# A change to a kernel

A Trainium2 kernel in raw Bass. Each change is traced through the code before it is run; then its result is given, and at the end why.

## The inputs

From the reference program:

~~~python
kernel_name = 'mk_conv_seq_d2_conv_nchw256_e588f0'
~~~

The reference program's inputs, by name, type and shape:

~~~text
x: float32 [8, 256, 128, 128]
L0_conv_pw1_w: float32 [256, 256]
L0_conv_pw1_b: float32 [256]
L0_conv_fc1_w: float32 [512, 256]
L0_conv_fc1_b: float32 [512]
L0_conv_fc2_w: float32 [256, 512]
L0_conv_fc2_b: float32 [256]
L0_conv_off_w: float32 [6, 256]
L0_conv_off_b: float32 [6]
L0_conv_dw3: float32 [256, 1, 3, 3]
L0_conv_dw5: float32 [256, 1, 5, 5]
L0_conv_dw7: float32 [256, 1, 7, 7]
L0_conv_pw_w: float32 [256, 768]
L0_conv_pw_b: float32 [256]
L1_conv_w_in: float32 [16, 256]
L1_conv_w_out: float32 [256, 16]
~~~

## The kernel

This version passes the check below. Parts that the changes do not touch are left out, as marked.

~~~python
from contextlib import ExitStack
import numpy as np
import concourse.bass as bass
from concourse import mybir
F32 = mybir.dt.float32
F16 = mybir.dt.float16
ALU = mybir.AluOpType
ACT = mybir.ActivationFunctionType
AX = mybir.AxisListType
P = 128
B, C = 8, 256
KH = C // P
PIX = P * P
ROWS = 4
CHUNK = ROWS * P
NCH = P // ROWS
XSLOTS = 4
PAD = 3
YP = P + 2 * PAD
TAP_ROWS = [(0, 3), (-1, 3), (1, 3), (-2, 2), (2, 2), (-3, 1), (3, 1)]
TSLOTS = sum(k for _, k in TAP_ROWS)
TCOLS = TSLOTS * P
PERIOD = 8
VCH = 4
BL = 32
HALF = NCH // 2
CR = 4
NV = P // VCH
HID = 2 * C
M = 16
NBINS = 180
OUT3 = 3 * P
OHU = 16
NOH = P // OHU
PW_SCALE = 64.0
PW1_SCALE = 8.0
# ... lines 37 to 42 stand in the diff
        def sb(name, shape, dt=F32):
            return ctx.enter_context(nc.sbuf_tensor(name, shape, dt))
        def sem(name):
            return ctx.enter_context(nc.semaphore(name))
        names = ["w1T", "b1col", "fc1b", "fc2bB", "offT", "offbB", "pwT", "pwb", "winT",
                 "dft_fwd", "dft_c", "dft_s", "dft_ns", "inv_cs", "inv_nsc", "inv_c", "inv_ns",
                 "ident", "lower", "theta", "gain_lo", "gain_d", "high16", "band", "istap", "binrow", "centers"]
        k = {}
        for name in names:
            src = t[name]
            k[name] = sb("k_" + name, list(src.shape), F16 if name == "band" else F32)
        bias_hl = sb("bias_hl", [BL + 1, CHUNK], F16)
        w1h = sb("w1h", [P, KH, C], F16)
        w1l = sb("w1l", [P, KH, C], F16)
        ones16 = sb("ones16", [P, P], F16)
        ones = sb("ones", [P, P])
        wo16 = sb("wo16", [3 * M, C], F16)
        wol = sb("wol", [3 * M, C], F16)
        zeros16 = sb("zeros16", [1, NBINS], F16)
        arena = sb("arena", [P, 2 * P * YP], F16)
        hT = [arena[:, i * P * YP:(i + 1) * P * YP].rearrange("p (c y) -> p c y", y=YP) for i in range(2)]
        work2 = sb("work2", [P, 2 * 2 * TCOLS + 4 * OUT3 * 2], F16)
        gst0 = 4 * TCOLS
        gst = [work2[:, gst0 + 2 * OUT3 * s:gst0 + 2 * OUT3 * (s + 1)].bitcast(F32) for s in range(4)]
        MP = M * P
        f1 = work2[:, 0:4 * MP].bitcast(F32).rearrange("p (m c) -> p m c", m=M)
        mag_a = work2[:, 0:2 * MP].bitcast(F32)
        mag_b = work2[:, 2 * MP:4 * MP].bitcast(F32)
        gn = work2[:, 0:8 * P].bitcast(F32).rearrange("p (i u) -> p i u", i=4)
        bins = work2[0:1, 4 * MP:4 * MP + 14 * (NBINS + 2)].bitcast(F32).rearrange("p (i b) -> p i b", i=7)
        b1row = work2[0:BL + 1, 0:2 * CHUNK].bitcast(F32)
        b1h = work2[0:BL + 1, 2 * CHUNK:3 * CHUNK]
        woT = work2[0:3 * M, 3 * CHUNK:3 * CHUNK + 2 * C].bitcast(F32)
        G = ROWS * OUT3
# ... lines 77 to 85 left out
        assert t3 >= 2 * G and CR == 4
        FC = 2 * KH * HID
        fc1T = work3[:, 4 * MP:4 * MP + FC].bitcast(F32).rearrange("p (h o) -> p h o", h=KH)
        fc2T = work3[:, 4 * MP + FC:4 * MP + 2 * FC].bitcast(F32).rearrange("p (h o) -> p h o", h=HID // P)
        work5 = sb("work5", [P, 2 * OHU * NBINS], F16)
        onehot = [work5[:, i * OHU * NBINS:(i + 1) * OHU * NBINS].rearrange("p (u b) -> p u b", u=OHU) for i in range(2)]
        at = [0]
        def temp(*shape):
            size = int(np.prod(shape))
            a = work5[:, at[0]:at[0] + 2 * size].bitcast(F32)
            at[0] += 2 * size
            return a.rearrange("p (a b) -> p a b", a=shape[0]) if len(shape) == 2 else a
        hidb, g2b, pwm = temp(HID // P, P), temp(KH, P), temp(3, C)
        z, zm, gt, eq, zd = temp(C), temp(C), temp(C), temp(C), temp(P)
        assert at[0] <= 2 * OHU * NBINS
# ... lines 101 to 106 left out
        vbase = [sb(f"vbase{i}", [P, VCH, TSLOTS, PERIOD]) for i in range(2)]
        vsum = sb("vsum", [P, VCH, TSLOTS, PERIOD])
        vhl = [[sb(f"v{'hl'[h]}{i}", [P, VCH, TSLOTS, PERIOD], F16) for h in range(2)] for i in range(2)]
# ... lines 110 to 112 left out
        xs = sb("xs", [P, KH, NCH])
        relu_hi = sb("relu_hi", [P, NCH])
        xsum = sb("xsum", [P, KH])
        gap = sb("gap", [P, KH])
        hid_raw = sb("hid_raw", [P, HID // P])
        hid = sb("hid", [P, HID // P])
# ... lines 119 to 124 left out
        off = sb("off", [P, 6])
        offt = sb("offt", [P, 6])
        th = sb("th", [P, 6])
        s1p = sb("s1p", [P, 3])
        rs = sb("rs", [P, 3])
        rq = sb("rq", [P, 3])
        R = sb("R", [P, TSLOTS])
        shifts = sb("shifts", [P, TSLOTS, PERIOD])
        sc = sb("sc", [P, 3])
# ... lines 134 to 143 left out
        ps = [ctx.enter_context(nc.psum_tensor(f"ps{i}", [P, 512], F32)) for i in range(8)]
        g_dram = nc.dram_tensor("conv_out", [P, P, OUT3], F32, kind="Internal").ap()
        y_dram = nc.dram_tensor("block_out", [KH, P, PIX], F32, kind="Internal").ap()
# ... lines 147 to 151 left out
        xh_done = sem("xh_done")
# ... lines 153 to 155 left out
        fc_pe, fc_act, fc_dve = sem("fc_pe"), sem("fc_act"), sem("fc_dve")
# ... lines 157 to 181 left out
        VS = 3 * NV
# ... lines 183 to 329 left out
        def _(pool):
# ... lines 331 to 336 left out
            def phase_a(n):
# ... lines 338 to 340 left out
                with pool.Fori(0, NCH) as c:
                    for h in range(2):
                        if h == 0:
                            pool.wait_ge(hi_done, n * NCH + (c + 1))
                        else:
                            pool.wait_ge(lo_done, n * NCH + (c + 1 + C2))
                        pool.sem_inc(passed["pool"], 1)
                        pool.wait_ge(sum_step, n * SS + c * 2 + (1 + h))
                        PL.tensor_tensor(relu_lo[:, :].rearrange("p (y c) -> p y c", y=ROWS),
                                         relu_lo[:, :].rearrange("p (y c) -> p y c", y=ROWS),
                                         hT[h][:, :, bass.ds(c * ROWS + PAD, ROWS)].rearrange("p c y -> p y c"), ALU.add)\
                            .then_inc(sum_step, 1)
            def load_taps(n, c, i):
                pool.wait_ge(v_step, n * VS + c * 6 + (3 * i + 1))
                pool.sem_inc(passed["pool"], 1)
                pool.dma_start(vbase[i][:], t["taps"][:, bass.ds((c * 2 + i) * VCH, VCH), :, :]).then_inc(v_in[i], 16)
            def split_taps(n, c, i, more=True):
                step = n * VS + c * 6 + 3 * i
                if more:
                    load_taps(n, c + i, 1 - i)
                pool.wait_ge(v_in[i], n * (16 * NV // 2) + c * 16 + 16)
                pool.wait_ge(v_step, step + CS)
                pool.sem_inc(passed["pool"], 1)
                PL.tensor_tensor(vsum[:], vbase[i][:], shifts[:].unsqueeze(1).to_broadcast([P, VCH, TSLOTS, PERIOD]),
                                 ALU.add).then_inc(v_step, 1)
                pool.wait_ge(t_ready, n * P + c * (2 * VCH) + (i * VCH + CV - VCH))
                pool.wait_ge(v_step, step + CS + 1)
                pool.sem_inc(passed["pool"], 1)
                PL.tensor_copy(vhl[i][0][:], vsum[:]).then_inc(v_step, 1)
                pool.wait_ge(v_step, step + CS + 2)
                PL.tensor_tensor(vhl[i][1][:], vsum[:], vhl[i][0][:], ALU.subtract).then_inc(v_step, 1)
            def add_block(n, j, s):
                pool.wait_ge(mix_out, (n - 1) * NCH + j * 4 + (s + 1 + C2))
                pool.wait_ge(x_in[s], n * XI + j * 16 + (XI1 + 16))
# ... lines 375 to 381 stand in the diff
                with pool.Fori(0, J4 - 1) as j:
                    for i in range(2):
                        split_taps(n, j * 2 + (i + 1), 0)
                        split_taps(n, j * 2 + (i + 1), 1)
                        if mix:
                            add_block(n, j, 2 * i)
                            add_block(n, j, 2 * i + 1)
                split_taps(n, NV // 2 - 1, 0)
                split_taps(n, NV // 2 - 1, 1, more=False)
                if mix:
                    for s in range(4):
                        add_block(n, J4 - 1, s)
            def phase_d(n):
                with pool.Fori(0, J4) as j:
                    for s in range(4):
                        pool.wait_ge(gh_done, n * NCH + j * 4 + (s + 1))
                        PL.tensor_tensor(glo[s % 2], gl[s % 2], gh[s % 2], ALU.subtract).then_inc(glo_done, 1)
            phase_a(0)
            phase_c(0, False)
            phase_d(0)
            with pool.Fori(1, B) as n:
                phase_a(n)
                phase_c(n, True)
                phase_d(n)
            with pool.Fori(0, J4) as j:
                for s in range(4):
                    add_block(B, j, s)
        @block.scalar
        def _(act):
            S = nc.scalar
            for s in range(4):
                act.sem_inc(g_out[s], 16)
            for s in range(2):
                act.sem_inc(y_out[s], 16)
            act.sem_inc(ha_out, C2)
            act.sem_inc(conv_out, CR)
            act.sem_inc(mix_out, C2)
            act.wait_ge(consts_in, 16 * (len(names) + 2))
            S.copy(wo16[:, :], woT).then_inc(setup, 1)
            act.wait_ge(setup, SETUP)
            def flat(ap):
                return ap.rearrange("p m c -> p (m c)")
            def high_input(n, j, s):
                act.wait_ge(x_in[s], n * XI + j * 16 + 16)
                for h in range(KH):
                    ins = S.activation(xh[s % 2][:, h, :], xr[s][:, h, :], ACT.Identity,
                                       accum_out=xs[:, h, bass.ds(j * 4 + s, 1)])
                ins.then_inc(xh_done, 1)
            def relu_chunk(n, j, s):
                g = s % 2
                act.wait_ge(ha_ready, n * NCH + j * 4 + (s + 1))
                act.wait_ge(ha_out, n * NCH + j * 4 + (s + 1))
                S.activation(relu_out[:, g, :], ps[g][:, :], ACT.Relu, bias=k["b1col"][:, 1:2], scale=1.0 / PW1_SCALE,
                             accum_out=relu_hi[:, bass.ds(j * 4 + s, 1)]).then_inc(ha_out, 1)
                act.wait_ge(hb_ready, n * NCH + j * 4 + (s + 1 + CX))
                S.activation(
                    hT[0][:, :, bass.ds((j * 4 + s) * ROWS + PAD, ROWS)].rearrange("p c y -> p y c"),
                    ps[2 + g][:, :].rearrange("p (y c) -> p y c", y=ROWS), ACT.Relu).then_inc(hi_done, 1)
            def phase_a(n):
                with act.Fori(0, J4 - 1) as j:
                    for s in range(4):
                        relu_chunk(n, j, s)
                        high_input(n, j + (s + 2) // 4, (s + 2) % 4)
                for s in range(4):
                    relu_chunk(n, J4 - 1, s)
# ... lines 447 to 453 stand in the diff
                S.activation(th[:, 3:6], offt[:, 3:6], ACT.Tanh).then_inc(fc_act, 1)
            def mix_group(n, j, g):
                act.wait_ge(mix_ready, (n - 1) * NCH + j * 4 + (g + 1))
                act.wait_ge(y_out[g % 2], (n - 1) * YI + j * 32 + (YI // 2 + 16 * (g // 2 + 1)))
                for h in range(KH):
                    ins = S.copy(yst[g % 2][:, h, :], ps[4 + 2 * (g % 2) + h][:, :])
                ins.then_inc(mix_out, 1)
            def phase_c(n, mix):
                with act.Fori(0, J4) as j:
                    for g in range(4):
                        for s in range(4):
                            act.wait_ge(conv_ready, n * P + j * 16 + (4 * g + s + 1 + CR))
                            act.wait_ge(g_out[s], n * (16 * P // 4) + j * 64 + 16 * (g + 1))
                            S.copy(gst[s], ps[s][:, 0:OUT3]).then_inc(conv_out, 1)
                        if mix:
                            mix_group(n, j, g)
            def phase_d(n):
                act.wait_ge(g_early, n * 16 + 16)
                act.sem_inc(passed["act"], 1)
                with act.Fori(0, J4) as j:
                    for s in range(4):
                        g = s % 2
                        act.wait_ge(g_in[g], n * (16 * NCH // 2) + j * 32 + 16 * (s // 2 + 1))
                        act.wait_ge(pw_ready, n * NCH + j * 4 + (s + 1))
                        S.copy(gh[g], gl[g]).then_inc(gh_done, 1)
                        act.wait_ge(x_in[s], n * XI + j * 16 + (2 * XI1 + 16))
                        for h in range(KH):
                            S.activation(xr[s][:, h, :], xr[s][:, h, :], ACT.Identity,
                                         bias=k["pwb"][:, h:h + 1]).then_inc(xb_done, 1)
            def phase_e1(n):
                for g in range(0, 8, 2):
                    act.wait_ge(l_pe, n * LP + (g + 1))
                    S.copy(flat(f1[:, 2 * g:2 * g + 2, :]), ps[g % 4][:, :]).then_inc(l_act, 1)
                for g in range(4):
                    act.wait_ge(l_pe, n * LP + (9 + 2 * g))
                    S.copy(flat(f2[:, 0, 4 * g:4 * g + 4, :]), ps[4 + g % 2][:, :]).then_inc(l_act, 1)
            def magnitudes(n):
                act.wait_ge(l_act, n * LA + 8)
                act.wait_ge(l_pe, n * LP + 16)
                S.activation(mag_a, flat(f2[:, 0, :, :]), ACT.Square).then_inc(l_act, 1)
                act.wait_ge(l_dve, n * LD + 10)
                S.activation(mag_b, mag_a, ACT.Sqrt).then_inc(l_act, 1)
            def columns_back(n, g):
                act.wait_ge(l_pe, n * LP + (19 + g))
                S.copy(flat(f1[:, 2 * g:2 * g + 2, :]), ps[g % 4][:, :]).then_inc(l_act, 1)
            def rows_back(n):
                for g in range(4):
                    act.wait_ge(l_pe, n * LP + (27 + g))
                    S.copy(flat(enh_hl[:, 0, 4 * g:4 * g + 4, :]), ps[4 + g % 3][:, :]).then_inc(l_act, 1)
            high_input(0, 0, 0)
            high_input(0, 0, 1)
            phase_a(0)
            phase_b(0)
            phase_c(0, False)
            phase_d(0)
            phase_e1(0)
            with act.Fori(1, B) as n:
                high_input(n, 0, 0)
# ... lines 512 to 520 stand in the diff
                phase_d(n)
                phase_e1(n)
            magnitudes(B - 1)
            for g in range(8):
                columns_back(B - 1, g)
            rows_back(B - 1)
            with act.Fori(0, J4) as j:
                for g in range(4):
                    mix_group(B, j, g)
        @block.vector
        def _(dve):
            V = nc.vector
            dve.sem_inc(x_used, CX)
            dve.sem_inc(lo_done, C2)
            dve.sem_inc(t_ready, CV)
            dve.sem_inc(xp_out, C2)
            V.memset(ones[:, :], 1.0).then_inc(setup, 1)
            V.memset(ones16[:, :], 1.0).then_inc(setup, 1)
            V.memset(zeros16[:, :], 0.0).then_inc(setup, 1)
            V.memset(hp[:, :], 0.0).then_inc(setup, 1)
            V.memset(bias_hl[:, :], 0.0).then_inc(setup, 1)
            dve.wait_ge(setup, SETUP - 7)
            V.tensor_scalar(b1h, b1row, PW1_SCALE, None, ALU.mult).then_inc(setup, 1)
            V.tensor_scalar(w1h[:, :, :], k["w1T"][:], PW1_SCALE, None, ALU.mult).then_inc(setup, 1)
            dve.wait_ge(setup, SETUP - 5)
            V.tensor_copy(bias_hl[0:1, :], b1h[0:1, :]).then_inc(setup, 1)
            V.scalar_tensor_tensor(out=bias_hl[BL:BL + 1, :], in0=b1row[BL:BL + 1, :], scalar=PW1_SCALE,
                                   in1=b1h[BL:BL + 1, :], op0=ALU.mult, op1=ALU.subtract).then_inc(setup, 1)
            V.scalar_tensor_tensor(out=w1l[:, :, :], in0=k["w1T"][:], scalar=PW1_SCALE, in1=w1h[:, :, :],
                                   op0=ALU.mult, op1=ALU.subtract).then_inc(setup, 1)
            V.tensor_copy(wol[0:2 * M, :], wo16[0:2 * M, :]).then_inc(setup, 1)
            V.tensor_tensor(wol[2 * M:3 * M, :], woT[2 * M:3 * M, :], wo16[2 * M:3 * M, :], ALU.subtract)\
                .then_inc(setup, 1)
            def flat(ap):
# ... lines 555 to 561 left out
            def low_input(n, j, s):
                dve.wait_ge(xh_done, n * NCH + j * 4 + (s + 1))
# ... lines 564 to 584 left out
                        if i % 2 == 0:
                            histogram_piece(n - 1, jj, i // 2)
                        chunk(n, jj, i)
                for c in range(NCH // 2, NCH):
                    chunk(n, c // 8, c % 8, more=c < NCH - 2)
                    if c == HALF:
                        histogram_out(n - 1)
                    if c == HALF + 2:
                        smooth(n - 1)
                    if c == HALF + 3:
                        find_peaks(n - 1)
                    if c == HALF + 4:
                        candidates(n - 1)
                    if c == HALF + 5:
                        take_largest(n - 1, 0)
                    if c == HALF + 6:
                        take_largest(n - 1, 1)
                    if c == HALF + 7:
                        single_peak(n - 1)
                    if c == HALF + 10:
                        near_peak(n - 1, 0)
                    if c == HALF + 11:
                        near_peak(n - 1, 1)
                    if c == HALF + 12:
                        gain_map(n - 1)
                    if c >= HALF + 12:
                        apply_gain(n - 1, c - HALF - 12)
            def phase_b(n):
                steps = [0]
                def step(ins):
                    steps[0] += 1
                    ins.then_inc(fc_dve, 1)
                def fc(ins):
                    step(ins)
# ... lines 619 to 655 stand in the diff
                fc(V.tensor_reduce(zc[:, :], zd, AX.X, ALU.add))
                fc(V.tensor_scalar(gt, zm, zc[:, 0:1], None, ALU.is_gt))
                fc(V.tensor_scalar(eq, zm, zc[:, 0:1], None, ALU.is_equal))
                fc(V.tensor_tensor(eq, eq, k["lower"][:], ALU.mult))
# ... lines 660 to 668 stand in the diff
            def phase_c(n):
                dve.sem_inc(passed["dve"], 1)
                with dve.Fori(0, NV // 2) as c:
                    for i in range(2):
                        dve.wait_ge(v_step, n * VS + c * 6 + (3 * i + CS + 3))
                        for ci in range(VCH):
                            u = ci % CR
                            dve.wait_ge(conv_ready, n * P + c * (2 * VCH) + (i * VCH + ci + 1))
                            for h in range(2):
                                ins = V.tensor_tensor(
                                    toep[u][h].rearrange("p (t a r) -> p t a r", t=TSLOTS, r=PERIOD),
                                    vhl[i][h][:, ci, :, :].unsqueeze(2).to_broadcast([P, TSLOTS, P // PERIOD, PERIOD]),
                                    k["band"][:].rearrange("p (a r) -> p a r", r=PERIOD).unsqueeze(1)
                                    .to_broadcast([P, TSLOTS, P // PERIOD, PERIOD]), ALU.mult)
                            ins.then_inc(t_ready, 1)
            def phase_d(n):
                def block_sum(j, s):
                    g = s % 2
                    dve.wait_ge(pw_ready, n * NCH + j * 4 + (s + 1 + C2))
                    dve.wait_ge(xb_done, n * (KH * NCH) + j * 8 + KH * (s + 1))
                    dve.wait_ge(y_out[g], n * YI + j * 32 + 16 * (s // 2 + 1))
                    dve.wait_ge(xp_ready, n * NCH + j * 4 + (s + 1))
                    for h in range(KH):
                        ins = V.scalar_tensor_tensor(out=yst[g][:, h, :], in0=ps[2 * g + h][:, :], scalar=1.0 / (PW1_SCALE * PW_SCALE),
                                                     in1=xr[s][:, h, :], op0=ALU.mult, op1=ALU.add)
                    ins.then_inc(x_used, 1)
                def project_out(j, s):
                    dve.wait_ge(xp_ready, n * NCH + j * 4 + (s + 1 + C2))
                    V.tensor_copy(xproj[:, :, bass.ds((j * 4 + s) * ROWS, ROWS)].rearrange("p m y -> p y m"),
                                  ps[4 + s % 2][:, 0:ROWS * M].rearrange("p (y m) -> p y m", y=ROWS)).then_inc(xp_out, 1)
                block_sum(0, 0)
                with dve.Fori(0, J4 - 1) as j:
                    for s in range(4):
                        block_sum(j + (s + 1) // 4, (s + 1) % 4)
# ... lines 703 to 722 left out
            def magnitudes(n):
# ... lines 724 to 726 left out
                link(n, V.tensor_tensor(mag_b, flat(f2[:, 1, :, :]), flat(f2[:, 1, :, :]), ALU.mult))
                dve.wait_ge(l_act, n * LA + 9)
                link(n, V.tensor_tensor(mag_a, mag_a, mag_b, ALU.add))
                dve.wait_ge(l_act, n * LA + 10)
                link(n, V.tensor_reduce(mag[:, :], mag_b.rearrange("p (m u) -> p u m", m=M), AX.X, ALU.add))
                link(n, V.tensor_tensor(magm[:, :], mag[:, :], k["high16"][:], ALU.mult))
# ... lines 733 to 743 left out
            def smooth(n):
                dve.wait_ge(l_pe, n * LP + 17)
                link(n, V.tensor_copy(hp[:, 1:NBINS + 1], ps[5][0:1, 0:NBINS]))
                link(n, V.tensor_scalar(a_, hp[:, 0:N], 0.25, None, ALU.mult))
                link(n, V.scalar_tensor_tensor(out=b_, in0=hp[:, 1:N + 1], scalar=0.5, in1=a_, op0=ALU.mult, op1=ALU.add))
                link(n, V.scalar_tensor_tensor(out=es, in0=hp[:, 2:N + 2], scalar=0.25, in1=b_, op0=ALU.mult, op1=ALU.add))
                link(n, V.tensor_copy(e[:, 0:1], e[:, N:N + 1]))
                link(n, V.tensor_copy(e[:, N + 1:N + 2], e[:, 1:2]))
            def find_peaks(n):
                link(n, V.tensor_reduce(pc[:, 0:1], es, AX.X, ALU.add))
                link(n, V.tensor_scalar(pc[:, 1:2], pc[:, 0:1], 1.0 / N, None, ALU.mult))
# ... lines 755 to 757 left out
                link(n, V.tensor_tensor(p1, p1, a_, ALU.mult))
                link(n, V.tensor_tensor(p1, p1, b_, ALU.mult))
            def candidates(n):
                link(n, V.tensor_reduce(pc[:, 2:3], p1, AX.X, ALU.add))
                link(n, V.tensor_scalar(pc[:, 3:4], pc[:, 2:3], 0.5, None, ALU.is_lt))
                link(n, V.tensor_scalar(p1, p1, pc[:, 3:4], None, ALU.max))
                link(n, V.tensor_scalar(a_, p1, 1.0, BIG, ALU.subtract, ALU.mult))
                link(n, V.tensor_tensor(b_, p1, es, ALU.mult))
                link(n, V.tensor_tensor(msk, b_, a_, ALU.add))
            def take_largest(n, i):
                link(n, V.tensor_reduce(pc[:, 4 + i:5 + i], msk, AX.X, ALU.max))
                link(n, V.tensor_scalar(a_, msk, pc[:, 4 + i:5 + i], None, ALU.is_equal))
                link(n, V.scalar_tensor_tensor(out=key, in0=a_, scalar=-1000.0, in1=k["binrow"][:], op0=ALU.mult, op1=ALU.add))
                link(n, V.tensor_reduce(pc[:, 6 + i:7 + i], key, AX.X, ALU.min))
                link(n, V.tensor_scalar(oh1, key, pc[:, 6 + i:7 + i], None, ALU.is_equal))
                link(n, V.tensor_tensor(b_, oh1, k["centers"][:], ALU.mult))
                link(n, V.tensor_reduce(pc[:, 8 + i:9 + i], b_, AX.X, ALU.add))
                if i == 0:
                    link(n, V.scalar_tensor_tensor(out=msk, in0=oh1, scalar=-2.0 * BIG, in1=msk, op0=ALU.mult, op1=ALU.add))
            def single_peak(n):
                link(n, V.tensor_scalar(pc[:, 10:11], pc[:, 2:3], 1.5, None, ALU.is_gt))
                link(n, V.tensor_scalar(pc[:, 11:12], pc[:, 10:11], -1.0, 1.0, ALU.mult, ALU.add))
                link(n, V.tensor_tensor(pc[:, 12:13], pc[:, 8:9], pc[:, 11:12], ALU.mult))
                link(n, V.scalar_tensor_tensor(out=pc[:, 9:10], in0=pc[:, 9:10], scalar=pc[:, 10:11], in1=pc[:, 12:13],
                                               op0=ALU.mult, op1=ALU.add))
                assert done[0] == 51, done
            def near_peak(n, i):
# ... lines 785 to 788 left out
                link(n, V.scalar_tensor_tensor(out=gn[:, 3, :], in0=gn[:, 2, :], scalar=-1.0, in1=gn[:, 2, :],
                                               op0=ALU.mult, op1=ALU.max))
                link(n, V.tensor_scalar(gn[:, 2, :], gn[:, 3, :], -1.0, float(np.float32(np.pi)), ALU.mult, ALU.add))
                link(n, V.tensor_tensor(gn[:, 3, :], gn[:, 3, :], gn[:, 2, :], ALU.min))
                link(n, V.tensor_scalar(gn[:, i, :], gn[:, 3, :], float(np.float32(np.radians(15.0))), None, ALU.is_le))
            def gain_map(n):
                link(n, V.tensor_tensor(gn[:, 2, :], gn[:, 0, :], gn[:, 1, :], ALU.max))
                link(n, V.tensor_tensor(gn[:, 3, :], gn[:, 2, :], k["gain_d"][:], ALU.mult))
                link(n, V.tensor_tensor(gain[:, :], gn[:, 3, :], k["gain_lo"][:], ALU.add))
            def apply_gain(n, q):
                maps = f2[:, :, q * (M // 4):(q + 1) * (M // 4), :]
                st(n, V.tensor_tensor(maps, maps, gain[:, :].unsqueeze(1).unsqueeze(1).to_broadcast([P, 2, M // 4, P]),
                                      ALU.mult))
            def rows_back(n):
                assert done[0] == 69, done
# ... lines 804 to 807 left out
                assert done[0] == LD, done
# ... lines 809 to 846 left out
        def _(pe):
# ... lines 848 to 865 left out
            def chunk(n, jj, i):
                g = i % 2
                pe.wait_ge(xh_done, n * NCH + jj * 8 + (i + 1))
# ... lines 869 to 874 left out
                pe.sem_inc(passed["pe"], 1)
                for h in range(KH):
                    mm = T.matmul(ps[g][:, :], w1h[:, h, P:C], xl[g][:, h, :], start=False, stop=(h == KH - 1),
                                  skip_group_check=True)
                mm.then_inc(ha_ready, 1)
                pe.wait_ge(lo_done, n * NCH + jj * 8 + (i + 1))
                T.matmul(ps[2 + g][:, :], ones16[0:BL + 1, :], bias_hl[:, :], start=True, stop=False, skip_group_check=True)
                for r in range(ROWS):
                    for h in range(KH):
                        for part, w in ((xh, w1h), (xh, w1l), (xl, w1h)):
                            mm = T.matmul(ps[2 + g][:, r * P:(r + 1) * P], part[g][:, h, r * P:(r + 1) * P], w[:, h, 0:P],
                                          start=False, stop=(r == ROWS - 1 and h == KH - 1 and part is xl),
                                          skip_group_check=True)
                mm.then_inc(hb_ready, 1)
            def phase_a(n, enhance):
                if enhance:
                    for c in range(NCH):
                        chunk(n, c // 8, c % 8)
                        if c == 1:
                            pe.wait_ge(ms_done, (n - 1) * (2 * NOH) + 2)
                            start_histogram()
                        if c < HALF and c % 2:
                            histogram_piece(n - 1, c // 8, c % 8 // 2)
                        if c == HALF + 1:
                            histogram_sum(n - 1)
                        if c == HALF + 9:
                            spread_peaks(n - 1)
                else:
                    with pe.Fori(0, J4 // 2) as jj:
                        for i in range(8):
                            chunk(n, jj, i)
                pe.wait_ge(ha_out, n * NCH + (NCH + C2))
                pe.wait_ge(lo_done, n * NCH + (NCH + C2))
                pe.sem_inc(passed["pe"], 1)
            def relu_sums(n):
                pe.wait_ge(sum_step, n * SS + SS)
                pe.sem_inc(passed["pe"], 1)
                for y in range(ROWS):
# ... lines 913 to 924 stand in the diff
                                      start=(h == 0), stop=(h == KH - 1))
# ... lines 926 to 939 stand in the diff
            def mix_group(n, j, g):
                i = g // 2
                pe.wait_ge(e_in[i], (n - 1) * (32 * J4) + j * 32 + 32)
                pe.wait_ge(mix_out, (n - 1) * NCH + j * 4 + (g + 1))
                for h in range(KH):
                    mm = T.matmul(ps[4 + 2 * (g % 2) + h][:, :], wol[:, h * P:(h + 1) * P],
                                  enh_in[i][:, (g % 2) * CHUNK:(g % 2 + 1) * CHUNK], start=True, stop=True)
                mm.then_inc(mix_ready, 1)
            def phase_c(n, mix):
                with pe.Fori(0, J4) as j:
                    for c in range(16):
                        u = c % CR
                        pe.wait_ge(t_ready, n * P + j * 16 + (c + 1 + CV))
                        pe.wait_ge(conv_out, n * P + j * 16 + (c + 1))
                        col = 0
                        for i, (dy, q) in enumerate(TAP_ROWS):
                            for hd, hw in ((0, 0), (0, 1), (1, 0)):
                                mm = T.matmul(ps[u][:, 0:q * P],
                                              hT[hd][:, bass.ds(j * 16 + c, 1), PAD + dy:PAD + dy + P].rearrange("p c y -> p (c y)"),
                                              toep[u][hw][:, col:col + q * P],
                                              start=(i == 0 and hd + hw == 0), stop=(i == len(TAP_ROWS) - 1 and hd == 1),
                                              skip_group_check=True)
                            col += q * P
                        mm.then_inc(conv_ready, 1)
                        if mix and c % 4 == 3:
                            mix_group(n, j, c // 4)
            def phase_d(n):
                def pointwise(j, s):
                    g = s % 2
                    pe.wait_ge(gh_done, n * NCH + j * 4 + (s + 1))
                    pe.wait_ge(x_used, n * XQ + j * 4 + (s + CX + 2 * NCH - 1))
                    parts = [a.rearrange("p (y q x) -> p q y x", y=ROWS, q=3) for a in (gh[g], glo[g])]
                    for i, (w, d) in enumerate(((pwh, 0), (pwl, 0), (pwh, 1))):
# ... lines 973 to 989 left out
                pe.wait_ge(fc_dve, n * FD + FD)
# ... lines 991 to 1012 left out
                    if g >= 2:
                        pe.wait_ge(l_act, n * LA + (5 + g - 2))
                    T.matmul(ps[4 + g % 2][:, :], k["dft_c"][:], re, start=True, stop=False)
                    T.matmul(ps[4 + g % 2][:, :], k["dft_s"][:], im, start=False, stop=True).then_inc(l_pe, 1)
                    if g >= 2:
                        pe.wait_ge(l_dve, n * LD + (5 + g - 2))
                    T.matmul(ps[6 + g % 2][:, :], k["dft_c"][:], im, start=True, stop=False)
                    T.matmul(ps[6 + g % 2][:, :], k["dft_ns"][:], re, start=False, stop=True).then_inc(l_pe, 1)
            def histogram_sum(n):
                pe.wait_ge(l_dve, n * LD + 13)
                pe.sem_inc(passed["pe"], 1)
                T.matmul(ps[5][0:1, 0:NBINS], ones[0:2, 0:1], h2[:, :], start=True, stop=True).then_inc(l_pe, 1)
            def spread_peaks(n):
                pe.wait_ge(l_dve, n * LD + 51)
                pe.sem_inc(passed["pe"], 1)
                T.matmul(ps[6][:, 0:2], ones[0:1, :], pc[:, 8:10], start=True, stop=True).then_inc(l_pe, 1)
            def columns_back(n, g):
                pe.wait_ge(l_dve, n * LD + (66 + g // 2))
                pe.sem_inc(passed["pe"], 1)
                if g >= 4:
                    pe.wait_ge(l_act, n * LA + (11 + g - 4))
                for i in range(2):
                    m = 2 * g + i
                    T.matmul(ps[g % 4][:, i * 2 * P:(i + 1) * 2 * P], f2[:, 0, m, :], k["inv_cs"][:], start=True, stop=False)
                    mm = T.matmul(ps[g % 4][:, i * 2 * P:(i + 1) * 2 * P], f2[:, 1, m, :], k["inv_nsc"][:], start=False, stop=True)
                mm.then_inc(l_pe, 1)
            def rows_back(n):
                pe.wait_ge(l_act, n * LA + 18)
                for g in range(4):
                    if g == 3:
                        pe.wait_ge(l_dve, n * LD + 70)
                    for i in range(4):
                        m = 4 * g + i
                        T.matmul(ps[4 + g % 3][:, i * P:(i + 1) * P], f1[:, m, 0:P], k["inv_c"][:], start=True, stop=False)
# ... lines 1047 to 1074 stand in the diff
                phase_e1(n)
            pe.wait_ge(ms_done, (B - 1) * (2 * NOH) + 2)
            start_histogram()
            with pe.Fori(0, NOH // 4) as jj:
                for i in range(4):
                    histogram_piece(B - 1, jj, i)
            histogram_sum(B - 1)
            spread_peaks(B - 1)
            for g in range(8):
                columns_back(B - 1, g)
            rows_back(B - 1)
            with pe.Fori(0, J4) as j:
                for g in range(4):
                    mix_group(B, j, g)
def geometry():
    f = np.float32
    pi = f(np.pi)
    dy, dx = np.meshgrid(np.arange(-P // 2, P // 2, dtype=f), np.arange(-P // 2, P // 2, dtype=f), indexing="ij")
    angle = np.arctan2(dy.astype(np.float64), dx)
    theta = (angle.astype(f) + pi).astype(f)
    high = np.sqrt(dy * dy + dx * dx) > f(0.3 * (P // 2))
    step = (np.arange(NBINS, dtype=f) / f(NBINS)).astype(f)
    edges = np.concatenate([pi * step, [pi]]).astype(f)
    folded = np.mod((angle + np.pi).astype(f), pi)
    bins = np.clip(np.searchsorted(edges, folded.reshape(-1), side="left") - 1, 0, NBINS - 1).reshape(P, P)
    order = (np.arange(P) + P // 2) % P
    theta, high, bins = (a[np.ix_(order, order)] for a in (theta, high, bins))
    onehot = (bins[:, :, None] == np.arange(NBINS)).astype(np.float16)
    lo = np.where(high, f(0.8), f(1.0)).astype(f)
    hi = np.where(high, f(1.2), f(1.0)).astype(f)
    return {"theta": theta, "gain_lo": lo, "gain_d": (hi - lo).astype(f), "high16": high.astype(f) / f(M),
            "onehot": onehot, "binrow": np.arange(NBINS, dtype=f)[None],
            "centers": ((edges[:-1] + edges[1:]) * f(0.5)).astype(f)[None]}
def tables():
# ... lines 1109 to 1116 left out
    out["istap"] = tap_rows([np.ones((P, 1, size, size), np.float32) for size in (7, 5, 3)])[:, 0]
# ... lines 1118 to 1121 left out
def tap_rows(dws):
    padded = []
    for dw in dws:
        size = dw.shape[-1]
        full = np.zeros((P, 2 * PAD + 1, PERIOD), np.float32)
# ... lines 1127 to 1130 left out
    index = (np.arange(P)[:, None] - np.arange(PERIOD)[None, :] + PAD) % PERIOD
    return np.ascontiguousarray(np.moveaxis(rows[:, :, index], 2, 0))
def kernel(**inputs):
# ... lines 1134 to 1139 left out
    arrays = {
        "x": a["x"].reshape(B, KH, P, PIX),
        "w1T": halves(a[L0 + "pw1_w"].T), "b1col": halves(a[L0 + "pw1_b"]),
        "b1row": np.tile(a[L0 + "pw1_b"][:P], (BL + 1, ROWS)),
        "fc1T": halves(a[L0 + "fc1_w"].T), "fc1b": halves(a[L0 + "fc1_b"]),
        "fc2T": halves(a[L0 + "fc2_w"].T), "fc2bB": np.tile(a[L0 + "fc2_b"][None], (P, 1)),
        "offT": halves(a[L0 + "off_w"][order].T), "offbB": np.tile(a[L0 + "off_b"][order][None], (P, 1)),
        "pwT": np.transpose(pw, (2, 1, 0)), "pwb": halves(a[L0 + "pw_b"]),
# ... lines 1148 to 1155 left out
    t["out"] = nc.dram_tensor("out", (B, KH, P, PIX), F32, kind="ExternalOutput").ap()
# ... lines 1157 to 1159 left out
~~~

## The check

Each version is built for the chip and then run in the instruction-level simulator with its race detector on. The run must end, and the outputs must be finite and agree with the reference within bounds. A version can fail by a data race, a semaphore race, a deadlock, NaN or inf, wrong values, a read of memory that it has not written, or a refusal by the build. The simulator fills memory that was never written with NaN and refuses most reads of bytes that still belong to an earlier tile.

## Change 1, to the kernel above

~~~diff
--- before.py
+++ after.py
@@ -37,6 +37,7 @@
 SATURATED = 16.63553
 XQ = 3 * NCH
 FD, FA = 37, 3
+OFFSETS, SHIFTS = 24, 31
 LP, LA, LD = 30, 22, 73
 def build(nc, t):
     with ExitStack() as ctx:
@@ -375,7 +376,7 @@
                 PL.tensor_tensor(yst[s % 2][:], yst[s % 2][:], xr[s][:], ALU.add).then_inc(x_used, 1)
             def phase_c(n, mix):
                 load_taps(n, 0, 0)
-                pool.wait_ge(fc_dve, n * FD + 13)
+                pool.wait_ge(fc_dve, n * FD + SHIFTS)
                 pool.sem_inc(passed["pool"], 1)
                 split_taps(n, 0, 0)
                 split_taps(n, 0, 1)
@@ -447,7 +448,7 @@
                     if s < 2:
                         high_input(n, J4 - 1, s + 2)
             def phase_b(n):
-                act.wait_ge(fc_dve, n * FD + 6)
+                act.wait_ge(fc_dve, n * FD + OFFSETS)
                 S.activation(offt[:, :], off[:, :], ACT.Tanh).then_inc(fc_act, 1)
                 act.wait_ge(fc_act, n * FA + 1)
                 S.activation(th[:, 0:3], offt[:, 0:3], ACT.Tanh, scale=0.5).then_inc(fc_act, 1)
@@ -512,9 +513,10 @@
                 high_input(n, 0, 1)
                 magnitudes(n - 1)
                 phase_a(n)
-                columns_back(n - 1, 0)
+                for g in range(5):
+                    columns_back(n - 1, g)
                 phase_b(n)
-                for g in range(1, 8):
+                for g in range(5, 8):
                     columns_back(n - 1, g)
                 rows_back(n - 1)
                 phase_c(n, True)
@@ -619,37 +621,26 @@
                     dve.wait_ge(fc_dve, n * FD + steps[0])
                 def fc_products(i):
                     dve.wait_ge(fc_pe, n * 5 + (i + 1))
+                dve.wait_ge(xh_done, n * NCH + NCH)
+                fc(V.tensor_reduce(xsum[:, :], xs[:, :, :], AX.X, ALU.add))
+                fc_products(1)
+                fc(V.scalar_tensor_tensor(out=gap[:, :], in0=ps[7][:, 0:KH], scalar=1.0 / PIX, in1=k["b1col"][:],
+                                          op0=ALU.mult, op1=ALU.add))
+                fc_products(2)
+                fc(V.tensor_tensor(hid_raw[:, :], ps[7][:, KH:KH + HID // P], k["fc1b"][:], ALU.add))
+                fc(V.tensor_scalar(hid[:, :], hid_raw[:, :], 0.0, None, ALU.max))
+                for i in range(HID // P):
+                    fc(V.tensor_scalar(hidb[:, i, :], ones[:, :], hid[:, i:i + 1], None, ALU.mult))
+                assert steps[0] == 8, steps
                 dve.wait_ge(ha_out, n * NCH + (NCH + C2))
                 fc(V.tensor_reduce(g2[:, 1:2], relu_hi[:, :], AX.X, ALU.add))
-                fc_products(1)
+                fc_products(3)
                 step(V.tensor_scalar(g2s[:, 0:1], ps[7][:, 6:7], 1.0 / (PW1_SCALE * PIX), None, ALU.mult))
                 fc(V.tensor_scalar(g2s[:, 1:2], g2[:, 1:2], 1.0 / PIX, None, ALU.mult))
                 for i in range(KH):
                     fc(V.tensor_scalar(g2b[:, i, :], ones[:, :], g2s[:, i:i + 1], None, ALU.mult))
-                fc_products(2)
-                fc(V.tensor_tensor(off[:, :], ps[7][:, 8:14], k["offbB"][:], ALU.add))
-                dve.wait_ge(fc_act, n * FA + FA)
-                fc(V.tensor_scalar(s1p[:, :], th[:, 0:3], 0.5, 1.5, ALU.mult, ALU.add))
-                fc(V.reciprocal(rs[:, :], s1p[:, :]))
-                fc(V.tensor_tensor(rq[:, :], th[:, 3:6], rs[:, :], ALU.mult))
-                at = 0
-                for q, rows_q in (3, 3), (2, 2), (1, 2):
-                    fc(V.tensor_copy(R[:, at:at + rows_q * q].rearrange("p (a q) -> p a q", q=q),
-                                     rq[:, 0:q].unsqueeze(1).to_broadcast([P, rows_q, q])))
-                    at += rows_q * q
-                fc(V.tensor_tensor(shifts[:], R[:, :].unsqueeze(2).to_broadcast([P, TSLOTS, PERIOD]), k["istap"][:], ALU.mult))
                 assert steps[0] == 13, steps
-                dve.wait_ge(xh_done, n * NCH + NCH)
-                fc(V.tensor_reduce(xsum[:, :], xs[:, :, :], AX.X, ALU.add))
-                fc_products(3)
-                fc(V.scalar_tensor_tensor(out=gap[:, :], in0=ps[7][:, 0:KH], scalar=1.0 / PIX, in1=k["b1col"][:],
-                                          op0=ALU.mult, op1=ALU.add))
                 fc_products(4)
-                fc(V.tensor_tensor(hid_raw[:, :], ps[7][:, KH:KH + HID // P], k["fc1b"][:], ALU.add))
-                fc(V.tensor_scalar(hid[:, :], hid_raw[:, :], 0.0, None, ALU.max))
-                for i in range(HID // P):
-                    fc(V.tensor_scalar(hidb[:, i, :], ones[:, :], hid[:, i:i + 1], None, ALU.mult))
-                fc_products(5)
                 fc(V.tensor_tensor(z, ps[7][:, 2 * P:2 * P + C], k["fc2bB"][:], ALU.add))
                 fc(V.tensor_scalar(zm, z, SATURATED, None, ALU.min))
                 fc(V.tensor_tensor(zd, zm[:, 0:P], k["ident"][:], ALU.mult))
@@ -660,9 +651,25 @@
                 fc(V.tensor_tensor(gt, gt, eq, ALU.add))
                 fc(V.tensor_reduce(rank[:, :], gt, AX.X, ALU.add))
                 fc(V.tensor_scalar(mask[:, :], rank[:, :], float(P) - 0.5, None, ALU.is_lt))
+                fc_products(5)
+                fc(V.tensor_tensor(off[:, :], ps[7][:, 8:14], k["offbB"][:], ALU.add))
+                assert steps[0] == OFFSETS, steps
+                dve.wait_ge(fc_act, n * FA + FA)
+                fc(V.tensor_scalar(s1p[:, :], th[:, 0:3], 0.5, 1.5, ALU.mult, ALU.add))
+                fc(V.reciprocal(rs[:, :], s1p[:, :]))
+                fc(V.tensor_tensor(rq[:, :], th[:, 3:6], rs[:, :], ALU.mult))
+                at = 0
+                for q, rows_q in (3, 3), (2, 2), (1, 2):
+                    step(V.tensor_copy(R[:, at:at + rows_q * q].rearrange("p (a q) -> p a q", q=q),
+                                       rq[:, 0:q].unsqueeze(1).to_broadcast([P, rows_q, q])))
+                    at += rows_q * q
+                dve.wait_ge(fc_dve, n * FD + steps[0])
+                fc(V.tensor_tensor(shifts[:], R[:, :].unsqueeze(2).to_broadcast([P, TSLOTS, PERIOD]), k["istap"][:], ALU.mult))
+                assert steps[0] == SHIFTS, steps
                 fc(V.tensor_scalar(sc[:, :], s1p[:, :], mask[:, 0:1], PW_SCALE, ALU.mult, ALU.mult))
                 for q in range(3):
-                    fc(V.tensor_scalar(pwm[:, q, :], k["pwT"][:, q, :], sc[:, q:q + 1], None, ALU.mult))
+                    step(V.tensor_scalar(pwm[:, q, :], k["pwT"][:, q, :], sc[:, q:q + 1], None, ALU.mult))
+                dve.wait_ge(fc_dve, n * FD + steps[0])
                 fc(V.tensor_copy(pwh[:, :, :], pwm))
                 fc(V.tensor_tensor(pwl[:, :, :], pwm, pwh[:, :, :], ALU.subtract))
                 assert steps[0] == FD, steps
@@ -913,12 +920,12 @@
                     mm = T.matmul(ps[7][:, 6:7], relu_lo[:, y * P:(y + 1) * P], ones[:, 0:1], start=(y == 0), stop=(y == ROWS - 1))
                 mm.then_inc(fc_pe, 1)
             def offset_products(n):
-                pe.wait_ge(fc_dve, n * FD + 5)
+                pe.wait_ge(fc_dve, n * FD + 13)
                 for h in range(KH):
                     mm = T.matmul(ps[7][:, 8:14], g2b[:, h, :], k["offT"][:, h, :], start=(h == 0), stop=(h == KH - 1))
                 mm.then_inc(fc_pe, 1)
             def mean_products(n):
-                pe.wait_ge(fc_dve, n * FD + 14)
+                pe.wait_ge(fc_dve, n * FD + 1)
                 for o in range(KH):
                     for h in range(KH):
                         mm = T.matmul(ps[7][:, o:o + 1], k["w1T"][:, h, o * P:(o + 1) * P], xsum[:, h:h + 1],
@@ -926,14 +933,14 @@
                 mm.then_inc(fc_pe, 1)
             def fc1_products(n):
                 pe.wait_ge(fcw_in, n * 32 + 32)
-                pe.wait_ge(fc_dve, n * FD + 15)
+                pe.wait_ge(fc_dve, n * FD + 2)
                 for o in range(HID // P):
                     for h in range(KH):
                         mm = T.matmul(ps[7][:, KH + o:KH + o + 1], fc1T[:, h, o * P:(o + 1) * P], gap[:, h:h + 1],
                                       start=(h == 0), stop=(h == KH - 1))
                 mm.then_inc(fc_pe, 1)
             def fc2_products(n):
-                pe.wait_ge(fc_dve, n * FD + 21)
+                pe.wait_ge(fc_dve, n * FD + 8)
                 for i in range(HID // P):
                     mm = T.matmul(ps[7][:, 2 * P:2 * P + C], hidb[:, i, :], fc2T[:, i, :], start=(i == 0), stop=(i == HID // P - 1))
                 mm.then_inc(fc_pe, 1)
@@ -1047,28 +1054,28 @@
                         mm = T.matmul(ps[4 + g % 3][:, i * P:(i + 1) * P], f1[:, m, P:2 * P], k["inv_ns"][:], start=False, stop=True)
                     mm.then_inc(l_pe, 1)
             phase_a(0, False)
-            relu_sums(0)
-            offset_products(0)
             mean_products(0)
             fc1_products(0)
+            relu_sums(0)
             fc2_products(0)
+            offset_products(0)
             phase_c(0, False)
             phase_d(0)
             phase_e1(0)
             with pe.Fori(1, B) as n:
                 phase_a(n, True)
                 columns_back(n - 1, 0)
+                mean_products(n)
+                columns_back(n - 1, 1)
+                fc1_products(n)
+                columns_back(n - 1, 2)
                 relu_sums(n)
+                columns_back(n - 1, 3)
+                fc2_products(n)
+                columns_back(n - 1, 4)
                 offset_products(n)
-                for g in range(1, 4):
+                for g in range(5, 8):
                     columns_back(n - 1, g)
-                mean_products(n)
-                columns_back(n - 1, 4)
-                fc1_products(n)
-                columns_back(n - 1, 5)
-                columns_back(n - 1, 6)
-                fc2_products(n)
-                columns_back(n - 1, 7)
                 rows_back(n - 1)
                 phase_c(n, True)
                 phase_d(n)
~~~

### Trace

1. The hunks, in diff order:
- Constants `OFFSETS, SHIFTS = 24, 31` are added.
- Pool `phase_c` waits `fc_dve` 31 instead of 13.
- ACT `phase_b` waits `fc_dve` 24 instead of 6.
- ACT runs `columns_back` 0..4 before `phase_b` and 5..7 after it.
- DVE `phase_b` is reordered: mean, fc1 and `hidb` come first, then the relu sum and `g2b`, then the `z` ranking, then offsets, shifts, `sc` and `pwm`. Some `fc` calls become `step` plus one wait.
- The PE waits on `fc_dve` become offset 13, mean 1, fc1 2 and fc2 8.
- PE order becomes mean, fc1, relu, fc2, offset, with `columns_back` calls interleaved. All five groups write bank `ps[7]`.

2. DVE count, with HID/P = 4:
- `xsum` 1, `gap` 2, `hid_raw` 3, `hid` 4, `hidb` 5..8. The assert on 8 holds.
- `g2` 9, `g2s` 10 and 11, `g2b` 12 and 13. The assert on 13 holds.
- `z` 14, `zm` 15, `zd` 16, `zc` 17, `gt` 18, `eq` 19, `eq*lower` 20, `gt+eq` 21, `rank` 22, `mask` 23, `off` 24 = OFFSETS.
- `s1p` 25, `rs` 26, `rq` 27, the three `R` copies 28..30, `shifts` 31 = SHIFTS.
- `sc` 32, `pwm` 33..35, `pwh` 36, `pwl` 37 = FD.
No build assert fires.

3. Do the consumers see their producers? Mean waits for 1 (`xsum`), fc1 for 2 (`gap`), fc2 for 8 (all of `hidb`), offset for 13 (both `g2b`). ACT reads `off` at 24 and Pool reads `shifts` at 31. All match.

4. `fc_products(i)` waits for `n*5 + i + 1`. In the old code product 1 was `relu_sums` alone, while offset waited for DVE step 5, so `fc_pe` must carry a starting 1 from lines left out. With it, the i-th PE group satisfies `fc_products(i)`. New PE order: mean 1, fc1 2, relu 3, fc2 4, offset 5. DVE uses 1 for `ps[7][:,0:2]`, 2 for columns 2:6, 3 for column 6, 4 for 256:512 and 5 for 8:14. The numbering agrees.

5. Can the new loop deadlock? PE `columns_back(4)` needs `l_act >= 11`, the first ACT copy. ACT now makes copies 0..4 before `phase_b`, so it comes. ACT blocks at `fc_dve` 24, which needs `offset_products`, issued after PE group 4. Group 5 then needs `l_act` 12, already given by copy 1. Its DVE need, `66 + g // 2`, is met by `apply_gain` during DVE phase_a, before `phase_b`. No cycle appears in the printed lines. The condition under which fc weights are loaded (`fcw_in`) is left out.

6. Dropped waits: the three `R` copies write columns 0:9, 9:13 and 13:15, reading only `rq`, which was waited for; one wait follows before `shifts` reads `R`. The three `pwm` writes are disjoint, `sc` was waited for, and one wait precedes `pwh`. These close.

7. Does earlier use of work5 hit `onehot`? DVE writes `hidb` after fc1 completes, and PE issues fc1 after all of phase_a, where the histogram matmuls that read `onehot` stand. MATMULs complete in program order per the Trainium skill's TensorE page, so `onehot` is finished.

8. Now bank `ps[7]`. In the old code each PE write waited for the DVE read of the previous product: offset for 5 (after column 6 was read at 2), mean for 14 (after `off` at 6), fc1 for 15 (`gap`), fc2 for 21 (after `hid_raw` at 16). Is that still so?
- fc1 waits for 2, and `gap` at step 2 is the read of columns 0:2. Ordered.
- `relu_sums` prints only `pe.wait_ge(sum_step, n * SS + SS)`, a count of the relu additions. DVE step 3 reads `ps[7][:, KH:KH + HID // P]`, columns 2:6, once fc1 has finished. Nothing makes PE wait for step 3 before it writes `ps[7][:, 6:7]`.

9. The first such trip is n = 0. PE issues mean, fc1 and relu back to back. When fc1 completes, `fc_pe` reaches 3 and DVE begins `hid_raw`. If `sum_step` is already SS, PE writes column 6 of the same bank on all 128 partitions at that moment. If Pool lags, the two separate by chance only. The columns differ but the bank and quadrants are the same.

10. Next is fc2. It waits for `fc_dve` 8, reached once `hidb` is done. The DVE read of column 6 is step 10, released by the end of `relu_sums`. PE with 8 already seen starts fc2 at `ps[7][:, 2 * P:2 * P + C]` right after `relu_sums`, while DVE reads `ps[7][:, 6:7]`. Step 10 is not among fc2's conditions, so this pair is unordered too.

11. Then offset: it waits for 13. The `z` read of columns 256:512 is step 14, released by fc2's completion. If DVE finished `g2b` during fc2, then offset writes `ps[7][:, 8:14]` as DVE reads 256 columns. For n >= 1 `columns_back` 2, 3 and 4 stand between the groups, using banks 2, 3 and 0; they add time for DVE but no wait for steps 3, 10 or 14. At n = 0 not even that time exists.

12. Is disjointness of columns enough? The Trainium skill's PSUM page says a TensorE write and a VectorE read in one bank and quadrant at the same time raise a collision even at disjoint columns, and that guarding has to go by bank and quadrant rather than address. So three new pairs are real conflicts. As data, every column keeps its value, since each accumulation group finishes before the next `start=True`; wrong values do not follow from the group order.

13. Forecast: counts, asserts, operands and the cross-engine cycle hold up. The faults are the three unordered PE-write/DVE-read pairs on `ps[7]`. The plainest is `relu_sums` or fc2 against the reads at steps 3 and 10 in the first image, where no filler stands between. A race report on that PSUM bank should come first. The remaining doubt is whether the accesses are judged by bank or by bytes.

Verdict before the run: it fails with a data race (chance of passing: 20 in 100).

### Result

The version failed with a data race.

~~~text
PsumBankConflict: PSUM bank conflict (core 0): PE WRITE(ps7) and the earlier DVE READ(ps7) both use PSUM bank 7, partitions 0-31, and nothing orders them: the earlier instruction is DVE instruction #79 and engine PE is only synchronized with DVE instructions through #78.
Prior Instruction I-3804 : DVE TensorTensor wait:S[fc_pe]>=3 out=[dt.float32@hid_raw_set:[[4, 128], [1, 4]]] in=[dt.float32@ps7_set+2:[[512, 128], [1, 4]], dt.float32@k_fc1b_set:[[4, 128], [1, 4]]] op=AluOpType.add  update:S[fc_dve]++1
Current Instruction I-5763 :  PE Matmult out=[dt.float32@ps7_set+6:[[512, 128], [1, 1]]] in=[dt.float32@ones_set:[[128, 128], [1, 1]], dt.float32@relu_lo_set:[[512, 128], [1, 128]]] start_tensor_calc=True stop_tensor_calc=False tile_size=(128, 128) tile_position=(0, 0) 
~~~

## Trying a fix

Steps 8 and 9 found this: DVE #79, waiting `fc_pe` 3, reads `ps7+2` for `hid_raw`; PE, synchronized through #78, writes `ps7+6`. Steps 10 and 11 give the siblings. `relu_sums` must wait for 3, fc2 for 11 (past `g2s`), offset for 14 (`z`).

~~~diff
--- before.py
+++ after.py
@@ -917,9 +917,10 @@
                 pe.wait_ge(sum_step, n * SS + SS)
                 pe.sem_inc(passed["pe"], 1)
+                pe.wait_ge(fc_dve, n * FD + 3)
                 for y in range(ROWS):
                     mm = T.matmul(ps[7][:, 6:7], relu_lo[:, y * P:(y + 1) * P], ones[:, 0:1], start=(y == 0), stop=(y == ROWS - 1))
                 mm.then_inc(fc_pe, 1)
             def offset_products(n):
-                pe.wait_ge(fc_dve, n * FD + 13)
+                pe.wait_ge(fc_dve, n * FD + 14)
                 for h in range(KH):
                     mm = T.matmul(ps[7][:, 8:14], g2b[:, h, :], k["offT"][:, h, :], start=(h == 0), stop=(h == KH - 1))
@@ -941,5 +942,5 @@
                 mm.then_inc(fc_pe, 1)
             def fc2_products(n):
-                pe.wait_ge(fc_dve, n * FD + 8)
+                pe.wait_ge(fc_dve, n * FD + 11)
                 for i in range(HID // P):
                     mm = T.matmul(ps[7][:, 2 * P:2 * P + C], hidb[:, i, :], fc2T[:, i, :], start=(i == 0), stop=(i == HID // P - 1))
~~~

Every `ps[7]` group now follows the DVE read of the preceding product. The waits cannot form a cycle: steps 3, 11 and 14 need only fc1, relu and fc2, each issued earlier. Waiting for 11 rather than 10 counts both unseparated increments, and DVE waits for 11 before 12. The remaining risk lies in left-out lines, chiefly the load of the fc weights and other waits tied to the old order. Chance of passing: 84 in 100.

The patched version passed the check.

The run confirms that the three waits together clear the report with no deadlock; no hunk was run alone, and the patched version was not run on a chip. The patch cures the fault and keeps the new order of products, giving up PE's freedom to overlap those reads. For the bank, the read at step 10 is the one that fc2 has to follow; 11 adds a little order. "need only fc1, relu and fc2" leaves out `ha_out` before step 9, which PE already awaits in `phase_a`.

## Why change 1 failed

The Trainium skill's PSUM page gives the rule: two engines on one bank and quadrant need ordering even at disjoint columns. It measures `PSUM_COLLISION` and mostly wrong data in colliding reads, so a chip would be exposed whenever the accesses overlap. This kernel was not run on one. Before the change `relu_sums` came first, and fc2's wait for 21 covered the `hid_raw` read at step 16.

The trace in hindsight. Step 8 decided it: "Nothing makes PE wait for step 3". Steps 10 and 11 named two more pairs; the message does not report them, but the code shows them and the patched version orders both, with 11 and 14. The counts in step 2 hold when recounted.

Step 4 inferred the starting 1 on `fc_pe` from left-out lines; the message's wait on `hid_raw` agrees with it. Step 5 left `fcw_in` to unseen lines. The doubt in step 13, bank or bytes, is settled: the checker objects to one bank at different columns.

To carry over. When products that share a PSUM bank and quadrant are reordered, recompute for each TensorE write the completion count of the last access there by VectorE or ScalarE, at any columns. A wait that covers only the product's own input can miss that access.
